# A change to a kernel

A Trainium2 kernel in raw Bass. Each change is traced through the code before it is run; then its result is given, and at the end why.

## The inputs

From the reference program:

~~~python
kernel_name = 'mk_flamingo_gated_d1_seqx_r4_9ecc74'
~~~

The reference program's inputs, by name, type and shape:

~~~text
x: float32 [16, 128, 512]
ctx_2048: float32 [16, 128, 512]
g_xattn: float32 [1]
g_ffn: float32 [1]
L0_xattn_Wq: float32 [128, 128]
L0_xattn_bq: float32 [128]
L0_xattn_Wk: float32 [128, 128]
L0_xattn_bk: float32 [128]
L0_xattn_Wv: float32 [128, 128]
L0_xattn_bv: float32 [128]
L0_xattn_Wo: float32 [128, 128]
L0_xattn_bo: float32 [128]
L0_ffn_gate_up_packed: int32 [2816, 64]
L0_ffn_gate_up_scales: float16 [4, 2816]
L0_ffn_down_packed: int32 [512, 176]
L0_ffn_down_scales: float16 [11, 512]
~~~

## The kernel

This version passes the check below. Parts that the changes do not touch are left out, as marked.

~~~python
from contextlib import ExitStack
import numpy as np
import concourse.bass as bass
from concourse import mybir
ALU = mybir.AluOpType
ACT = mybir.ActivationFunctionType
AXIS_X = mybir.AxisListType.X
F32 = mybir.dt.float32
F32R = mybir.dt.float32r
BF16 = mybir.dt.bfloat16
F16 = mybir.dt.float16
FP8E3 = mybir.dt.float8e3
U32 = mybir.dt.uint32
P = 128
B = 16
T = 512
HEADS = 8
KC = P // HEADS
ROT = KC // 2
KT = T // P
INNER = 1408
IT = INNER // P
GU = 2 * INNER // P
LN_EPS = 1e-5
RMS_EPS = 1e-6
SCORE_SCALE = KC ** -0.5
STACK = 64
PARTS = 3
MAX_ROWS = 2
OFF = -200.0
QUAD = 4
GROUP = 4
GU_WORDS, DN_WORDS = GU * T // 8, KT * INNER // 8
WORDS = GU_WORDS + DN_WORDS
PIECES = (slice(0, GU_WORDS // 2), slice(GU_WORDS // 2, GU_WORDS), slice(GU_WORDS, WORDS))
UNITS = 4
RING = 3
TILES = HEADS * KT
PER_SLOT = TILES // (UNITS * QUAD)
HALF_LOADS = 10
SPLIT_STORES = 2
def score_tiles(unit, slot):
    ahead, n = (2, 0) if unit == UNITS - 1 else (1, unit + 1)
    first = (n * QUAD + slot) * PER_SLOT
    return ahead, list(range(first, first + PER_SLOT))
def bank_before(at, n):
    return at - (RING if n >= RING else TILES - max(m for m in range(TILES) if m % RING == n) + n)
def turn_of(b, p):
    return b // 2 if isinstance(b, int) else (b - p) // 2
def attend(nc, d, keep):
    with ExitStack() as ctx:
        sb = lambda name, shape, dt: ctx.enter_context(nc.sbuf_tensor(name, shape, dt))
        ps = lambda name, shape, dt: ctx.enter_context(nc.psum_tensor(name, shape, dt))
        sem = lambda name: ctx.enter_context(nc.semaphore(name))
# ... lines 55 to 86 left out
        bias_o, gate_bias = sb("bias_o", [P, 1], F32), sb("gate_bias", [P, 1], F32)
        gate_in = sb("gate_in", [P, 2], F32)
        part_a, part_b = (sb(n, [P, WORDS], U32) for n in ("part_a", "part_b"))
        packed, sign = (probs[p][:].rearrange("p h k t -> p (h k t)").bitcast(U32)[:, 0:WORDS] for p in two)
# ... lines 91 to 98 left out
        misc_ps = ps("misc_ps", [P, T], F32)
        gates_in = sem("gates_in")
        weights_in = sem("weights_in")
        const_in = sem("const_in")
        packed_in = [sem(f"packed_in_{piece}") for piece in ("gate", "up", "down")]
        scales_in = sem("scales_in")
# ... lines 105 to 109 left out
        blank = sem("blank")
        consts = sem("consts")
        gated = sem("gated")
        loaded = [sem(f"loaded{p}") for p in two]
        cv_in = sem("cv_in")
# ... lines 115 to 125 left out
        rotated = sem("rotated")
        heads = sem("heads1")
        rests = sem("rests1")
        stored = [sem(f"stored{p}") for p in two]
# ... lines 130 to 155 left out
        WEIGHTS, CONSTS, BLANKS = 16 * 3, 16 * 8, 4
        CONSTS_BIAS, CONSTS_ONES, CONSTS_ALL = 5, 7, 8
# ... lines 158 to 163 left out
        with nc.Block() as block:
            def load_inputs(sp, b, p):
                sp.dma_start(xt[p][:], d["x"][bass.ds(b, 1)].rearrange("a p t -> (a p) t")).then_inc(loaded[p], 16)
                sp.dma_start(ct[p][:], d["ctx"][bass.ds(b, 1)].rearrange("a p t -> (a p) t")).then_inc(loaded[p], 16)
            def load_cv(sp, b):
                sp.dma_start(cv[:], d["ctx"][bass.ds(b, 1)].rearrange("a p t -> (a p) t")).then_inc(cv_in, 16)
            def store_split(sp, b, p):
                sp.wait_ge(rests, 2 * b + 2)
                for w in two:
                    rows = keep["qk_dram"][bass.ds(b, 1), :, :, w * ROT:(w + 1) * ROT].rearrange("a q h c s t -> (a q h) c (s t)")
                    sp.dma_start(rows, split[p][:, w].bitcast(F32).rearrange("p s t -> p (s t)")).then_inc(stored[p], 16)
            def load_half(sp, b, p, h):
                sp.wait_ge(stored[p], turn_of(b, p) * 16 * SPLIT_STORES + 16 * SPLIT_STORES)
                slots = slice(2 * h, 2 * h + 2)
                both = slice(0, 2 * KC)
                for stack, which, parts in ((q_stack, 0, ((0, 1, both), (2 * KC, 1, slice(0, 2 * KC, 2)))),
                                            (k_stack, 1, ((0, 2, slice(0, 2 * KC, 2)), (1, 2, slice(0, 2 * KC, 2)),
                                                          (2 * KC, 1, slice(1, 2 * KC, 2))))):
                    src = keep["qk_dram"][bass.ds(b, 1), which].rearrange("a (j two) c s t -> two (a c s) j t", two=2)
                    for odd in two:
                        for row, step, take in parts:
                            n = len(range(2 * KC)[take])
                            at = STACK * odd + row
                            rows = stack[p][at:at + (n - 1) * step + 1:step, :, :].bitcast(F32)
                            if which == 0:
                                rows = rows.rearrange("c (j two) t -> c j two t", two=2)[:, :, odd, :]
                            sp.dma_start(rows[:, slots, :], src[odd, take, slots, :]).then_inc(half_in[p][h], 16)
            def load_max(sp, b, p):
                sp.wait_ge(max_neg, b + 1)
                for r in range(MAX_ROWS):
                    row = P - MAX_ROWS + r
                    sp.dma_start(q_stack[p][row:row + 1, :, :].bitcast(F32).rearrange("a h t -> a (h t)"),
                                 neg_max[p][:, r, :].bitcast(F32)).then_inc(max_in[p], 16)
            def load_x(sp, b, p):
                sp.dma_start(x_res[p][:], d["x"][bass.ds(b, 1)].rearrange("a p t -> (a p) t")).then_inc(x_in[p], 16)
            def store_x(sp, b, p):
                sp.wait_ge(x_ok, b + 1)
                sp.dma_start(keep["x_dram"][bass.ds(b, 1)].rearrange("a p t -> (a p) t"), x_res[p][:]).then_inc(x_stored[p], 16)
            def sync_step(sp, b, p, left):
                if left and not starting(b, 1):
                    sp.wait_ge(st_done, b * TILES)
                    load_half(sp, b + 1, 1 - p, 1)
                if left:
                    sp.wait_ge(v_done, b + 1)
                    load_cv(sp, b + 1)
                if left >= 4:
                    sp.wait_ge(pass_done, b + 3)
                    load_inputs(sp, b + 4, p)
                if not starting(b, 2):
                    store_x(sp, b - 2, p)
                if left >= 2:
                    sp.wait_ge(st_done, b * TILES + TILES // 2)
                    load_half(sp, b + 2, p, 0)
                if left >= 3:
                    store_split(sp, b + 3, 1 - p)
                if not starting(b, 2):
                    sp.wait_ge(x_stored[p], turn_of(b, p) * 16)
                    load_x(sp, b, p)
                if left:
                    load_max(sp, b + 1, 1 - p)
            @block.sync
            def _(sp):
                load_inputs(sp, 0, 0)
                for n, name in enumerate(("g_xattn", "g_ffn")):
                    sp.dma_start(gate_in[:, n:n + 1], d[name].rearrange("(a n) -> a n", a=1).to_broadcast([P, 1])).then_inc(gates_in, 16)
                for out, name in ((wq, "wqT"), (wk, "wkT"), (bias, "qk_bias")):
                    sp.dma_start(out[:], d[name]).then_inc(weights_in, 16)
                load_inputs(sp, 1, 1)
                for out, name in ((cos, "cos"), (sin, "sin"), (wv, "wvT"), (keep["ident"], "ident"),
                                  (wo, "woT"), (other_rows, "other_rows")):
                    sp.dma_start(out[:], d[name]).then_inc(const_in, 16)
                sp.dma_start(bias_v[:], d["bv"].rearrange("(a n) -> a n", a=1).to_broadcast([P, P])).then_inc(const_in, 16)
                sp.dma_start(bias_o[:], d["bo"].rearrange("(p a) -> p a", a=1)).then_inc(const_in, 16)
                load_cv(sp, 0)
                for n in range(2):
                    rows = slice(n * INNER, (n + 1) * INNER)
                    sp.dma_start(packed[:, PIECES[n]].rearrange("p (t w) -> p t w", t=IT),
                                 d["gate_up_packed"][rows, :].rearrange("(t p) w -> p t w", p=P)).then_inc(packed_in[n], 16)
                sp.dma_start(packed[:, PIECES[2]].rearrange("p (t w) -> p t w", t=KT),
                             d["down_packed"].rearrange("(t p) w -> p t w", p=P)).then_inc(packed_in[2], 16)
                sp.dma_start(gu_sc16[:], d["gate_up_scales"].rearrange("g (t o) -> (g t) o", o=P)).then_inc(scales_in, 16)
                sp.dma_start(dn_sc16[:], d["down_scales"].rearrange("g (t o) -> (g t) o", o=P)).then_inc(scales_in, 16)
                for b in two:
                    sp.wait_ge(pass_done, b + 1)
                    load_inputs(sp, b + 2, b)
                sp.wait_ge(blank, BLANKS)
                store_split(sp, 0, 0)
                for h in two:
                    load_half(sp, 0, 0, h)
                store_split(sp, 1, 1)
                for h in two:
                    load_half(sp, 1, 1, h)
                store_split(sp, 2, 0)
                for b in two:
                    load_x(sp, b, b)
                load_max(sp, 0, 0)
                for b in two:
                    sync_step(sp, b, b, B - 1 - b)
                with sp.Fori(1, B // 2 - 2) as i:
                    for p in two:
                        sync_step(sp, i * 2 + p, p, 4)
                for b in range(B - 4, B):
                    sync_step(sp, b, b % 2, B - 1 - b)
                for b in (B - 2, B - 1):
                    store_x(sp, b, b % 2)
            def project_rot(pe, n, p, out):
                pe.wait_ge(normed, n + 1)
                pe.wait_ge(loaded[p], turn_of(n, p) * 32 + 32)
                for rows, w, x in ((halves[0], wq, xn), (halves[1], wk, ct)):
                    last = nc.tensor.matmul(out[rows], w[:, halves[0]], x[p][:], start=True, stop=True)
                last.then_inc(rot_done, 1)
            def project_pass(pe, n, p, out):
                for rows, w, x in ((halves[0], wq, xn), (halves[1], wk, ct)):
                    last = nc.tensor.matmul(out[rows], w[:, halves[1]], x[p][:], start=True, stop=True)
                last.then_inc(pass_done, 1)
            def project_v(pe, b):
                pe.wait_ge(cv_in, b * 16 + 16)
                for k in range(KT):
                    last = nc.tensor.matmul(misc_ps[:, k * P:(k + 1) * P], cv[:, k * P:(k + 1) * P], wv[:], start=True, stop=True)
                last.then_inc(v_done, 1)
            def score(pe, b, p, tiles):
                rows = slice(0, P - MAX_ROWS)
                for n in tiles:
                    head, qt = n // KT, n % KT
                    at = b * TILES + n
                    if n % (TILES // 2) == 0:
                        pe.wait_ge(half_in[p][n // (TILES // 2)], turn_of(b, p) * 16 * HALF_LOADS + 16 * HALF_LOADS)
                    if not (starting(b, 1) and n < RING):
                        pe.wait_ge(maxed, bank_before(at, n) + 1)
                    nc.tensor.matmul(s_ps[n % RING][:], q_stack[p][rows, head, qt * P:(qt + 1) * P],
                                     k_stack[p][rows, head // 2, :], start=True, stop=True).then_inc(scored, 1)
            def turn_max(pe, b, p):
                pe.wait_ge(maxed, b * TILES + TILES)
                pe.wait_ge(v_ready, b + 1)
                nc.tensor.transpose(misc_ps[0:HEADS * KT, 0:P], row_max[p][:].rearrange("p h k -> p (h k)"),
                                    keep["ident"][:]).then_inc(max_turned, 1)
            def values(pe, b, p, half, part):
                quad = half // 2
                at = b * UNITS + half
                kt = 2 * (half % 2) + part
                if part == 0:
                    pe.wait_ge(expd, (at + 1) * 2 * QUAD)
                    if half == 0:
                        pe.wait_ge(v_ready, b + 1)
                    if half % 2 == 0 and not (starting(b, 1) and quad == 0):
                        pe.wait_ge(pv_out, b * 2 + quad)
                for j in range(QUAD):
                    last = nc.tensor.matmul(pv_ps[2 * KC * j:2 * KC * (j + 1), :], v_ones[p][:, kt, quad * QUAD + j, :],
                                            probs[half % 2][:, j, part, :], start=(kt == 0), stop=(kt == KT - 1))
                if part == 1:
                    last.then_inc(pv_done, 1)
            def mix(pe, b):
                pe.wait_ge(quad_done, b * 2 + 2)
                nc.tensor.matmul(misc_ps[:], wo[:], heads_out[:], start=True, stop=True).then_inc(mixed, 1)
            def misc_free(pe, b):
                if starting(b, 2):
                    pe.wait_ge(max_neg, b + 1)
                else:
                    pe.wait_ge(attn_ok, b - 1)
            def tensor_step(pe, b, p, left):
                for unit in range(UNITS):
                    for slot in range(QUAD):
                        ahead, tiles = score_tiles(unit, slot)
                        if ahead > left:
                            tiles = []
                        score(pe, b + ahead, (p + ahead) % 2, tiles[:1])
                        if unit == 0 and slot == 0:
                            pe.wait_ge(max_in[p], (turn_of(b, p) + 1) * 16 * MAX_ROWS)
                        head = (unit // 2) * QUAD + slot
                        for k in range(2):
                            n = 2 * (unit * QUAD + slot) + k
                            if not (starting(b, 1) and n < RING):
                                pe.wait_ge(expd, bank_before(b * TILES + n, n) + 1)
                            kt = 2 * (unit % 2) + k
                            nc.tensor.matmul(st_ps[n % RING][:], k_stack[p][:, head // 2, kt * P:(kt + 1) * P],
                                             q_stack[p][:, head, :], start=True, stop=True).then_inc(st_done, 1)
                        score(pe, b + ahead, (p + ahead) % 2, tiles[1:])
                        if unit == UNITS - 1 and slot == 0 and left:
                            turn_max(pe, b + 1, 1 - p)
                        if slot % 2 and unit:
                            values(pe, b, p, unit - 1, slot // 2)
                        elif slot % 2 and not starting(b, 1):
                            values(pe, b - 1, 1 - p, UNITS - 1, slot // 2)
                        if unit == 0 and slot == 1 and left >= 3:
                            misc_free(pe, b)
                            project_rot(pe, b + 3, 1 - p, misc_ps)
                        if unit == 1 and slot == 0 and left >= 3:
                            pe.wait_ge(biased, 2 * b + 7)
                            project_pass(pe, b + 3, 1 - p, misc_ps)
                        if unit == 2 and slot == 0 and left:
                            if left >= 3:
                                pe.wait_ge(heads, 2 * b + 7)
                            else:
                                misc_free(pe, b)
                            project_v(pe, b + 1)
                        if unit == 3 and slot == 2 and not starting(b, 1):
                            if left:
                                pe.wait_ge(max_neg, b + 2)
                            else:
                                misc_free(pe, b)
                            mix(pe, b - 1)
            @block.tensor
            def _(pe):
                pe.wait_ge(weights_in, WEIGHTS)
                for n in range(3):
                    if n == 2:
                        pe.wait_ge(const_in, CONSTS)
                        project_v(pe, 0)
                        pe.wait_ge(heads, 1)
                    project_rot(pe, n, n % 2, first_banks[n][0])
                    project_pass(pe, n, n % 2, first_banks[n][1])
                pe.wait_ge(scales_f32, 2)
                nc.tensor.transpose(pv_ps[:, 0:KT * GU], gu_sc32[:], keep["ident"][0:KT * GU, 0:KT * GU]).then_inc(scales_t, 1)
                nc.tensor.transpose(pv_ps[:, KT * GU:KT * GU + IT * KT], dn_sc32[:],
                                    keep["ident"][0:IT * KT, 0:IT * KT]).then_inc(scales_t, 1)
                pe.wait_ge(heads, 5)
                score(pe, 0, 0, range(TILES))
                turn_max(pe, 0, 0)
                score(pe, 1, 1, range(TILES // UNITS))
                pe.wait_ge(scales_ok, 2)
                for b in two:
                    tensor_step(pe, b, b, B - 1 - b)
                with pe.Fori(1, B // 2 - 2) as i:
                    for p in two:
                        tensor_step(pe, i * 2 + p, p, 4)
                for b in range(B - 4, B):
                    tensor_step(pe, b, b % 2, B - 1 - b)
                for part in range(2):
                    values(pe, B - 1, 1, UNITS - 1, part)
                pe.wait_ge(attn_ok, B - 1)
                mix(pe, B - 1)
            def inverse_dev(act, n, p):
                act.wait_ge(stat, n * 2 + 2)
                nc.scalar.activation(rstd[p][:, 0:1], moments[p][:, 1:2], ACT.Ln, bias=eps[:]).then_inc(var_log, 1)
                act.wait_ge(var_log, n + 1)
                nc.scalar.activation(rstd[p][:, 1:2], rstd[p][:, 0:1], ACT.Exp, scale=-0.5).then_inc(dev, 1)
            def bias_rot(act, n, p, rot_ps):
                act.wait_ge(rot_done, n + 1)
                nc.scalar.activation(proj[p][:, 0], rot_ps, ACT.Identity, bias=bias[:, 0:1], scale=scale[:]).then_inc(biased, 1)
            def bias_pass(act, n, p, pass_ps):
                act.wait_ge(pass_done, n + 1)
                if not starting(n, 2):
                    act.wait_ge(rests, n * 2 - 3)
                nc.scalar.activation(proj[p][:, 1], pass_ps, ACT.Identity, bias=bias[:, 1:2], scale=scale[:]).then_inc(biased, 1)
            def head_pass(act, n, p, pass_ps):
                if not starting(n, 2):
                    act.wait_ge(stored[p], turn_of(n, p) * 16 * SPLIT_STORES)
                nc.scalar.activation(split[p][:, 1, 0], pass_ps, ACT.Identity, bias=bias[:, 1:2], scale=scale[:]).then_inc(heads, 1)
            def head_rot(act, n, p):
                act.wait_ge(rotated, n + 1)
                nc.scalar.activation(split[p][:, 0, 0], swap[p][:], ACT.Copy).then_inc(heads, 1)
            def quad_out(act, b, quad):
                act.wait_ge(pv_done, b * UNITS + 2 * quad + 2)
                if not (starting(b, 1) and quad == 0):
                    act.wait_ge(quad_done, b * 2 + quad)
                nc.scalar.activation(sums_of[:], pv_ps[:], ACT.Copy).then_inc(pv_out, 1)
            def quad_inverse(act, b, quad):
                act.wait_ge(sums_up, b * 2 + quad + 1)
                nc.scalar.activation(scale_of[:], scale_of[:], ACT.Ln).then_inc(logs, 1)
                act.wait_ge(logs, b * 2 + quad + 1)
                nc.scalar.activation(scale_of[:], scale_of[:], ACT.Exp, bias=other_rows[:, quad:quad + 1], scale=-1.0).then_inc(inverses, 1)
            def gate(act, b):
                act.wait_ge(mixed, b + 1)
                if not starting(b, 1):
                    act.wait_ge(x_ok, b)
                nc.scalar.activation(attn[:], misc_ps[:], ACT.Identity, bias=gate_bias[:], scale=keep["gates"][:, 0:1]).then_inc(attn_ok, 1)
            def scalar_step(act, b, p, left):
                first = starting(b, 1)
                for unit in range(UNITS):
                    done = (b - 1, 1) if unit == 1 else (b, 0)
                    for slot in range(QUAD):
                        if slot == 0 and unit % 2 and not (first and unit == 1):
                            quad_out(act, *done)
                        for k in range(2):
                            n = 2 * (unit * QUAD + slot) + k
                            act.wait_ge(st_done, b * TILES + n + 1)
                            if slot == 0 and k == 0 and not (first and unit < 2):
                                act.wait_ge(pv_done, b * UNITS + unit - 1)
                            nc.scalar.activation(probs[unit % 2][:, slot, k], st_ps[n % RING][:], ACT.Exp).then_inc(expd, 1)
                        if left >= 3:
                            if unit == 0 and slot == 2:
                                bias_rot(act, b + 3, 1 - p, misc_ps[:])
                            if unit == 1 and slot == 1:
                                bias_pass(act, b + 3, 1 - p, misc_ps[:])
                            if unit == 1 and slot == 2:
                                head_pass(act, b + 3, 1 - p, misc_ps[:])
                            if unit == 2 and slot == 0:
                                head_rot(act, b + 3, 1 - p)
                        if left >= 4 and unit == 2 and slot == 1:
                            inverse_dev(act, b + 4, p)
                        if slot == (3 if unit == 1 else 2) and unit % 2 and not (first and unit == 1):
                            quad_inverse(act, *done)
                        if slot == 3 and unit == 3 and not first:
                            gate(act, b - 1)
            @block.scalar
            def _(act):
                nc.scalar.preload_act_table_set("natural_log_exp_and_others")
                act.wait_ge(consts, CONSTS_BIAS)
                for n in two:
                    inverse_dev(act, n, n)
                for n in range(3):
                    bias_rot(act, n, n % 2, first_banks[n][0][:])
                    bias_pass(act, n, n % 2, first_banks[n][1][:])
                    head_pass(act, n, n % 2, first_banks[n][1][:])
                    head_rot(act, n, n % 2)
                    if n < 2:
                        inverse_dev(act, n + 2, n)
                    if n == 1:
                        act.wait_ge(scales_in, 32)
                        nc.scalar.activation(gu_sc32[:], gu_sc16[:], ACT.Copy, scale=4.0).then_inc(scales_f32, 1)
                        nc.scalar.activation(dn_sc32[:], dn_sc16[:], ACT.Copy, scale=4.0).then_inc(scales_f32, 1)
                act.wait_ge(gates_in, 32)
                nc.scalar.activation(keep["gates"][:], gate_in[:], ACT.Tanh).then_inc(gated, 1)
                nc.scalar.preload_act_table_set("natural_log_exp_and_others")
                act.wait_ge(consts, CONSTS_ALL)
                act.wait_ge(bits, 6 * len(PIECES))
                for b in two:
                    scalar_step(act, b, b, B - 1 - b)
                with act.Fori(1, B // 2 - 2) as i:
                    for p in two:
                        scalar_step(act, i * 2 + p, p, 4)
                for b in range(B - 4, B):
                    scalar_step(act, b, b % 2, B - 1 - b)
                quad_out(act, B - 1, 1)
                quad_inverse(act, B - 1, 1)
                gate(act, B - 1)
            def quad_scale(engine, tensor_tensor, b, quad):
                engine.wait_ge(inverses, b * 2 + quad + 1)
                if quad == 0:
                    if not starting(b, 1):
                        engine.wait_ge(mixed, b)
                    tensor_tensor(heads_out[:], sums_of[:], scale_of[:], ALU.mult).then_inc(quad_done, 1)
                else:
                    tensor_tensor(quad_out1[:], sums_of[:], scale_of[:], ALU.mult).then_inc(quad_up, 1)
                    engine.wait_ge(quad_up, b + 1)
                    engine.wait_ge(quad_done, b * 2 + 1)
                    tensor_tensor(heads_out[:], heads_out[:], quad_out1[:], ALU.add).then_inc(quad_done, 1)
            def residual(engine, tensor_tensor, b, p):
                engine.wait_ge(x_in[p], turn_of(b, p) * 16 + 16)
                engine.wait_ge(attn_ok, b + 1)
                tensor_tensor(x_res[p][:], x_res[p][:], attn[:], ALU.add).then_inc(x_ok, 1)
            def statistics(dve, n, p):
                dve.wait_ge(loaded[p], turn_of(n, p) * 32 + 32)
                nc.vector.bn_stats(stats[p][:], xt[p][:]).then_inc(stat, 1)
                dve.wait_ge(stat, n * 2 + 1)
                dve.sem_inc(passed, 1)
                nc.vector.bn_aggr(moments[p][:], stats[p][:]).then_inc(stat, 1)
            def normalise(dve, n, p):
                dve.wait_ge(dev, n + 1)
                if not starting(n, 2):
                    dve.wait_ge(pass_done, n - 1)
                nc.vector.tensor_scalar(xn[p][:], xt[p][:], moments[p][:, 0:1], rstd[p][:, 1:2], ALU.subtract,
                                        ALU.mult).then_inc(normed, 1)
            def find_partners(dve, n, p):
                dve.wait_ge(biased, n * 2 + 1)
                if not starting(n, 2):
                    dve.wait_ge(rests, n * 2 - 2)
                dve.sem_inc(passed, 1)
                nc.vector.stream_shuffle(swap[p][:], proj[p][:, 0], partner).then_inc(swapped, 1)
            def take_v(dve, b, p):
                dve.wait_ge(v_done, b + 1)
                if not starting(b, 2):
                    dve.wait_ge(pv_done, b * UNITS - UNITS)
                for q in two:
                    quad = slice(q * QUAD, (q + 1) * QUAD)
                    last = nc.vector.tensor_tensor(
                        v_ones[p][:, :, quad, v_cols[q]], misc_ps[:].rearrange("p (k h c) -> p k h c", k=KT, c=KC)[:, :, quad, :],
                        bias_v[:].rearrange("p (h c) -> p h c", c=KC)[:, quad, :].unsqueeze(1).to_broadcast([P, KT, QUAD, KC]),
                        ALU.add)
                last.then_inc(v_ready, 1)
            def maxima(dve, b, p, tiles):
                for n in tiles:
                    head, qt = n // KT, n % KT
                    dve.wait_ge(scored, b * TILES + n + 1)
                    if n == 0 and not starting(b, 2):
                        dve.wait_ge(max_turned, b - 1)
                    nc.vector.tensor_reduce(row_max[p][:, head, qt:qt + 1], s_ps[n % RING][:], AXIS_X,
                                            ALU.max).then_inc(maxed, 1)
            def negate(dve, b, p):
                dve.wait_ge(max_turned, b + 1)
                if not starting(b, 2):
                    dve.wait_ge(max_in[p], turn_of(b, p) * 16 * MAX_ROWS)
                head, rest = neg_max[p][:, 0, :], neg_max[p][:, 1, :]
                nc.vector.tensor_scalar(head, misc_ps[0:HEADS * KT, 0:P], -1.0, None, ALU.mult).then_inc(max_head, 1)
                dve.wait_ge(max_head, b + 1)
                nc.vector.scalar_tensor_tensor(rest, misc_ps[0:HEADS * KT, 0:P], -1.0, head.bitcast(F32), ALU.mult,
                                               ALU.subtract).then_inc(max_neg, 1)
            def quad_sums(dve, b, quad):
                dve.wait_ge(pv_out, b * 2 + quad + 1)
                dve.sem_inc(passed, 1)
                nc.vector.stream_shuffle(scale_of[:], sums_of[:], spread[quad]).then_inc(sums_up, 1)
            def take_apart(dve, n):
                w = PIECES[n]
                dve.wait_ge(packed_in[n], 16)
                nc.vector.tensor_scalar(part_a[:, w], packed[:, w], 0x07070707, 3, ALU.bitwise_and,
                                        ALU.logical_shift_left).then_inc(bits, 1)
                nc.vector.tensor_scalar(sign[:, w], packed[:, w], 0x08080808, 4, ALU.bitwise_and,
                                        ALU.logical_shift_left).then_inc(bits, 1)
                nc.vector.tensor_scalar(part_b[:, w], packed[:, w], 0x70707070, 1, ALU.bitwise_and,
                                        ALU.logical_shift_right).then_inc(bits, 1)
                dve.wait_ge(bits, 6 * n + 3)
                nc.vector.tensor_tensor(part_a[:, w], part_a[:, w], sign[:, w], ALU.bitwise_or).then_inc(bits, 1)
                nc.vector.tensor_scalar(packed[:, w], packed[:, w], 0x80808080, None, ALU.bitwise_and).then_inc(bits, 1)
                dve.wait_ge(bits, 6 * n + 5)
                nc.vector.tensor_tensor(part_b[:, w], part_b[:, w], packed[:, w], ALU.bitwise_or).then_inc(bits, 1)
            def nibble_values(dve, n):
                vals, rows, part_of, piece, odd = parts_of_values[n]
                by = (part_a, part_b)[odd][:, PIECES[piece]].bitcast(FP8E3).rearrange("p (t c) -> p t c", t=part_of)
                first = rows.start - (IT if piece == 1 else 0)
                nc.vector.tensor_copy(vals[:, rows, odd, :], by[:, first:first + rows.stop - rows.start, :]).then_inc(vals_ok, 1)
            def vector_step(dve, b, p, left):
                for unit in range(UNITS):
                    done = (b - 1, 1) if unit == 1 else (b, 0)
                    for slot in range(QUAD):
                        ahead, tiles = score_tiles(unit, slot)
                        if ahead <= left:
                            maxima(dve, b + ahead, (p + ahead) % 2, tiles)
                        if not left and unit * QUAD + slot < len(parts_of_values):
                            nibble_values(dve, unit * QUAD + slot)
                        if unit == 0 and slot == 3 and left >= 3:
                            find_partners(dve, b + 3, 1 - p)
                        if unit % 2 and slot == 0 and not (starting(b, 1) and unit == 1):
                            quad_sums(dve, *done)
                        if unit == 1 and slot == 3 and left >= 4:
                            statistics(dve, b + 4, p)
                        if unit == 2 and slot == 1 and left:
                            take_v(dve, b + 1, 1 - p)
                        if unit == 3 and slot == 0 and left:
                            negate(dve, b + 1, 1 - p)
                        if unit == 3 and slot == 2 and left >= 4:
                            normalise(dve, b + 4, p)
            @block.vector
            def _(dve):
                nc.vector.memset(eps[:], LN_EPS).then_inc(consts, 1)
                nc.vector.memset(scale[halves[0], :], SCORE_SCALE).then_inc(consts, 1)
                nc.vector.memset(scale[halves[1], :], 1.0).then_inc(consts, 1)
                statistics(dve, 0, 0)
                dve.wait_ge(weights_in, WEIGHTS)
                dve.wait_ge(consts, 3)
                for column in two:
                    nc.vector.tensor_scalar(bias[:, column:column + 1], bias[:, column:column + 1], scale[:], None,
                                            ALU.mult).then_inc(consts, 1)
                normalise(dve, 0, 0)
                statistics(dve, 1, 1)
                for p in two:
                    nc.vector.memset(v_ones[p][:], 1.0).then_inc(consts, 1)
                normalise(dve, 1, 1)
                for n in range(3):
                    find_partners(dve, n, n % 2)
                    dve.wait_ge(const_in, CONSTS)
                    dve.wait_ge(swapped, n + 1)
                    nc.vector.tensor_tensor(swap[n % 2][:], swap[n % 2][:], sin[:], ALU.mult).then_inc(sine, 1)
                    if n == 0:
                        take_apart(dve, n)
                        dve.wait_ge(const_in, CONSTS)
                        dve.wait_ge(consts, CONSTS_ONES)
                        take_v(dve, 0, 0)
                    if n < 2:
                        statistics(dve, n + 2, n)
                        normalise(dve, n + 2, n)
                    if n:
                        take_apart(dve, n)
                dve.wait_ge(scales_t, 2)
                nc.vector.tensor_copy(keep["gu_sc"][:].rearrange("p g t -> p (g t)"), pv_ps[:, 0:KT * GU]).then_inc(scales_ok, 1)
                nc.vector.tensor_copy(keep["dn_sc"][:].rearrange("p g t -> p (g t)"), pv_ps[:, KT * GU:KT * GU + IT * KT]).then_inc(scales_ok, 1)
                maxima(dve, 0, 0, range(TILES))
                negate(dve, 0, 0)
                dve.wait_ge(gated, 1)
                nc.vector.tensor_tensor(gate_bias[:], bias_o[:], keep["gates"][:, 0:1], ALU.mult).then_inc(consts, 1)
                maxima(dve, 1, 1, range(TILES // UNITS))
                for b in two:
                    vector_step(dve, b, b, B - 1 - b)
                with dve.Fori(1, B // 2 - 2) as i:
                    for p in two:
                        vector_step(dve, i * 2 + p, p, 4)
                for b in range(B - 4, B):
                    vector_step(dve, b, b % 2, B - 1 - b)
                quad_sums(dve, B - 1, 1)
                quad_scale(dve, nc.vector.tensor_tensor, B - 1, 1)
                residual(dve, nc.vector.tensor_tensor, B - 1, 1)
            def rotate(pool, n, p):
                pool.wait_ge(swapped, n + 1)
                nc.gpsimd.tensor_tensor(proj[p][:, 0], proj[p][:, 0], cos[:], ALU.mult).then_inc(cosine, 1)
                if not starting(n, 3):
                    nc.gpsimd.tensor_tensor(swap[p][:], swap[p][:], sin[:], ALU.mult).then_inc(sine, 1)
                pool.wait_ge(cosine, n + 1)
                pool.wait_ge(sine, n + 1)
                nc.gpsimd.tensor_tensor(swap[p][:], swap[p][:], proj[p][:, 0], ALU.add).then_inc(rotated, 1)
            def rest_pass(pool, n, p):
                pool.wait_ge(heads, n * 2 + 1)
                nc.gpsimd.tensor_tensor(split[p][:, 1, 1], proj[p][:, 1], split[p][:, 1, 0].bitcast(F32),
                                        ALU.subtract).then_inc(rests, 1)
            def rest_rot(pool, n, p):
                pool.wait_ge(heads, n * 2 + 2)
                nc.gpsimd.tensor_tensor(split[p][:, 0, 1], swap[p][:], split[p][:, 0, 0].bitcast(F32),
                                        ALU.subtract).then_inc(rests, 1)
            def pool_step(pool, b, p, left):
                if not starting(b, 2):
                    residual(pool, nc.gpsimd.tensor_tensor, b - 2, p)
                if left >= 3:
                    rotate(pool, b + 3, 1 - p)
                    rest_pass(pool, b + 3, 1 - p)
                if not starting(b, 1):
                    quad_scale(pool, nc.gpsimd.tensor_tensor, b - 1, 1)
                if left >= 3:
                    rest_rot(pool, b + 3, 1 - p)
                quad_scale(pool, nc.gpsimd.tensor_tensor, b, 0)
            @block.gpsimd
            def _(pool):
                for tile in q_stack:
                    nc.gpsimd.memset(tile[:].bitcast(F32), 0.0).then_inc(blank, 1)
                for tile in k_stack:
                    nc.gpsimd.memset(tile[:].bitcast(F32), 1.0).then_inc(blank, 1)
                pool.wait_ge(const_in, CONSTS)
                for n in range(3):
                    rotate(pool, n, n % 2)
                    rest_pass(pool, n, n % 2)
                    rest_rot(pool, n, n % 2)
                for b in two:
                    pool_step(pool, b, b, B - 1 - b)
                with pool.Fori(1, B // 2 - 2) as i:
                    for p in two:
                        pool_step(pool, i * 2 + p, p, 4)
# ... lines 687 to 689 left out
AHEAD = 4
TILES_W = GU + KT * -(-IT // KT)
def feed_forward(nc, d, keep):
    with ExitStack() as ctx:
        sb = lambda name, shape, dt: ctx.enter_context(nc.sbuf_tensor(name, shape, dt))
        ps = lambda name, shape, dt: ctx.enter_context(nc.psum_tensor(name, shape, dt))
        sem = lambda name: ctx.enter_context(nc.semaphore(name))
        two = range(2)
        groups = B // GROUP
        ORDER = [k for bank in ((IT - 2) % 2, (IT - 1) % 2) for k in (2 * bank, 2 * bank + 1)]
# ... lines 700 to 717 left out
        xg_in = [sem(f"xg_in{p}") for p in two]
        consts = sem("consts3")
        stat = sem("stat3")
        dev = sem("dev3")
        inv = sem("inv3")
        normed = sem("normed3")
        turned = sem("turned3")
        heads = sem("heads3")
        rests = sem("rests3")
        gu_done = sem("gu_done")
# ... lines 728 to 747 left out
        LOOPED = GU // AHEAD
        STATS, LN, TURN, BEHIND = (LOOPED - 1) * AHEAD, LOOPED * AHEAD, GU, GU + 6
        def source(t):
            if isinstance(t, int) and t >= GU:
                row, g0, n = chunks[t - GU]
                return n, [dn_vals[:, row, o, g0 * 64:(g0 + n) * 64] for o in range(2)], dn_sc[:, g0:g0 + n, row]
            return (KT, [gu_vals[:, bass.ds(t, 1), o, :].rearrange("p a c -> p (a c)") for o in range(2)],
                    gu_sc[:, :, bass.ds(t, 1)].rearrange("p g a -> p (g a)"))
        def place(kind, t):
            if isinstance(t, int) and t >= GU:
                row, g0, n = chunks[t - GU]
                return keep["dn_" + kind][:, g0:g0 + n, row * P:(row + 1) * P]
            return keep["gu_" + kind][:, :, bass.ds(t * P, P)]
        def scale_tile(tensor_tensor, t, p):
            n, vals, scales = source(t)
            for odd in range(2):
                out = wtile[p][:, 0:n * P].rearrange("p (g c two) -> p g c two", g=n, two=2)[:, :, :, odd]
                last = tensor_tensor(out, vals[odd].rearrange("p (g c) -> p g c", g=n),
                                     scales.unsqueeze(2).to_broadcast([P, n, P // 2]), ALU.mult)
            last.then_inc(w_scaled[0 if p == 0 else 1], 1)
        with nc.Block() as block:
            @block.sync
            def _(sp):
                def load(g, p):
                    sp.dma_start(xg[p][:], keep["x_dram"][bass.ds(g * GROUP, GROUP)].rearrange("j p t -> p j t")).then_inc(xg_in[p], 16)
                def store(g):
                    for j in range(GROUP):
                        sp.wait_ge(y_ok, g * GROUP + j + 1)
                        sp.dma_start(d["out"][bass.ds(g * GROUP + j, 1)].rearrange("a p t -> (a p) t"), y_out[:, j]).then_inc(stored, 16)
# ... lines 777 to 789 left out
            def weight_rest(dve, t, p):
                dve.wait_ge(w_heads, t + 1)
                nc.vector.tensor_tensor(place("rest", t), wt_ps[p][:, 0:source(t)[0], :], place("head", t).bitcast(F32),
                                        ALU.subtract).then_inc(w_rests, 1)
                if p == 0 and not (isinstance(t, int) and t + AHEAD >= TILES_W):
                    scale_tile(nc.vector.tensor_tensor, t + AHEAD, p)
            def statistics(dve, g, i, p):
                dve.wait_ge(xg_in[p], i * 16 + 16)
                for j in range(GROUP):
                    nc.vector.bn_stats(stats[:, j, :], xg[p][:, j, :]).then_inc(stat, 1)
                for j in range(GROUP):
                    dve.wait_ge(stat, g * 8 + j + 1)
                    nc.vector.bn_aggr(moments[:, j, :], stats[:, j, :]).then_inc(stat, 1)
            def normalise(dve, g, p):
                dve.wait_ge(dev, g + 1)
                nc.vector.reciprocal(rstd[:, 1, :], rstd[:, 0, :]).then_inc(inv, 1)
                dve.wait_ge(inv, g + 1)
                for j in range(GROUP):
                    nc.vector.tensor_scalar(xn[:, j, :], xg[p][:, j, :], moments[:, j, 0:1], rstd[:, 1, j:j + 1],
                                            ALU.subtract, ALU.mult).then_inc(normed, 1)
            def input_rests(dve, g, part):
                for n in (2 * part, 2 * part + 1):
                    k = ORDER[n]
                    dve.wait_ge(heads, g * 8 + 2 * n + 2)
                    nc.vector.tensor_tensor(x_rest[:, k], gu_ps[k // 2][:, k % 2], x_head[:, k].bitcast(F32),
                                            ALU.subtract).then_inc(rests, 1)
            def vector_group(dve, i, p, last):
                g = i * 2 + p
                for t in range(IT):
# ... lines 819 to 826 left out
                    if t == IT // 2 and not last:
                        statistics(dve, g + 1, i + p, 1 - p)
                        normalise(dve, g + 1, 1 - p)
                    if t == IT - 2 and not last:
                        input_rests(dve, g + 1, 0)
                if not last:
                    input_rests(dve, g + 1, 1)
                for j in range(GROUP):
# ... lines 835 to 837 left out
                    dve.wait_ge(scaled, at * 2 + 1)
                    nc.vector.tensor_scalar(rms[:, 2, j:j + 1], rms[:, 2, j:j + 1], keep["gates"][:, 1:2], None,
                                            ALU.mult).then_inc(scaled, 1)
                    dve.wait_ge(scaled, at * 2 + 2)
# ... lines 842 to 844 left out
            def _(dve):
                nc.vector.memset(eps[:, 0:1], LN_EPS).then_inc(consts, 1)
                nc.vector.memset(eps[:, 1:2], RMS_EPS).then_inc(consts, 1)
                scale_tile(nc.vector.tensor_tensor, 0, 0)
                with dve.Fori(0, LOOPED - 1) as i:
                    for p in range(AHEAD):
                        weight_rest(dve, i * AHEAD + p, p)
                for t in range((LOOPED - 1) * AHEAD, TILES_W):
                    if t == STATS:
                        statistics(dve, 0, 0, 0)
                    if t == LN:
                        normalise(dve, 0, 0)
                    if t == TURN:
                        for part in two:
# ... lines 859 to 868 left out
            def weight_head(act, t, p):
                act.wait_ge(w_turned, t + 1)
                nc.scalar.activation(place("head", t), wt_ps[p][:, 0:source(t)[0], :], ACT.Copy).then_inc(w_heads, 1)
            @block.gpsimd
            def _(pool):
                def step(t, p):
                    if not (isinstance(t, int) and t < AHEAD):
                        pool.wait_ge(w_turned, t - AHEAD + 1)
                    scale_tile(nc.gpsimd.tensor_tensor, t, p)
# ... lines 878 to 885 left out
            def deviations(act, g):
                act.wait_ge(stat, g * 8 + 8)
                nc.scalar.activation(rstd[:, 0, :], moments[:, :, 1], ACT.Sqrt, bias=eps[:, 0:1]).then_inc(dev, 1)
            def input_heads(act, g, part):
                for n in (2 * part, 2 * part + 1):
                    k = ORDER[n]
                    act.wait_ge(turned, g * KT + n + 1)
                    nc.scalar.activation(x_head[:, k], gu_ps[k // 2][:, k % 2], ACT.Copy).then_inc(heads, 1)
                    nc.scalar.activation(x_bf16[:, k], gu_ps[k // 2][:, k % 2], ACT.Copy).then_inc(heads, 1)
            def scalar_group(act, g, last):
                for t in range(IT):
# ... lines 897 to 908 left out
                if not last:
                    input_heads(act, g + 1, 1)
                nc.scalar.preload_act_table_set("sqrt_and_others")
                if not (isinstance(g, int) and g == 0):
                    act.wait_ge(stored, g * 16 * GROUP)
# ... lines 914 to 922 left out
            def _(act):
# ... lines 924 to 926 left out
                for t in range(LOOPED * AHEAD, TILES_W):
                    if t == LN:
                        act.wait_ge(consts, 2)
                        deviations(act, 0)
                    if t == TURN:
# ... lines 932 to 938 left out
            def turn_weight(pe, t, p):
                rounds = t // AHEAD if isinstance(t, int) else (t - p) // AHEAD
                pe.wait_ge(w_scaled[0 if p == 0 else 1], rounds + 1 if p == 0 else rounds * (AHEAD - 1) + p)
                if not (isinstance(t, int) and t < AHEAD):
                    pe.wait_ge(w_rests, t - AHEAD + 1)
                for k in range(source(t)[0]):
                    last = nc.tensor.transpose(wt_ps[p][:, k, :], wtile[p][:, k * P:(k + 1) * P], keep["ident"][:])
                last.then_inc(w_turned, 1)
            def gate_up(pe, g, t):
                at = g * IT + t
                if t == 0:
                    pe.wait_ge(heads, g * 8 + 8)
                    pe.wait_ge(rests, g * 4 + 4)
                elif t > 1:
# ... lines 953 to 977 left out
            def turn_inputs(pe, g, part):
                if part == 0:
                    pe.wait_ge(normed, g * GROUP + GROUP)
                for k in ORDER[2 * part:2 * part + 2]:
                    for j in range(GROUP):
                        last = nc.tensor.transpose(gu_ps[k // 2][:, k % 2, j * P:(j + 1) * P], xn[:, j, k * P:(k + 1) * P],
                                                   keep["ident"][:])
                    last.then_inc(turned, 1)
# ... lines 986 to 1019 left out
def build(nc, d):
    with ExitStack() as ctx:
        sb = lambda name, shape, dt: ctx.enter_context(nc.sbuf_tensor(name, shape, dt))
        keep = {
# ... lines 1024 to 1029 left out
            "x_stored": [ctx.enter_context(nc.semaphore(f"x_stored{p}")) for p in range(2)],
            "gates": sb("gates", [P, 2], F32),
            "qk_dram": nc.dram_tensor("qk_scratch", [B, 2, HEADS, KC, 2, T], F32).ap(),
            "x_dram": nc.dram_tensor("x_scratch", [B, P, T], F32).ap(),
# ... lines 1034 to 1042 left out
def kernel(**inputs):
# ... lines 1044 to 1054 left out
    arrays = {
# ... lines 1056 to 1061 left out
        "cos": np.tile(cos, (2 * HEADS, 1)).astype(np.float32), "sin": np.tile(sin, (2 * HEADS, 1)).astype(np.float32),
# ... lines 1063 to 1065 left out
    d = {name: nc.dram_tensor(name + "_dram", v.shape, mybir.dt.from_np(v.dtype), kind="ExternalInput").ap()
         for name, v in arrays.items()}
    d["out"] = nc.dram_tensor("out_dram", (B, P, T), F32, kind="ExternalOutput").ap()
# ... lines 1069 to 1072 left out
~~~

## The check

Each version is built for the chip and then run in the instruction-level simulator with its race detector on. The run must end, and the outputs must be finite and agree with the reference within bounds. A version can fail by a data race, a semaphore race, a deadlock, NaN or inf, wrong values, a read of memory that it has not written, or a refusal by the build. The simulator fills memory that was never written with NaN and refuses most reads of bytes that still belong to an earlier tile.

## Change 1, to the kernel above

~~~diff
--- before.py
+++ after.py
@@ -253,10 +253,10 @@
                 store_split(sp, 1, 1)
                 for h in two:
                     load_half(sp, 1, 1, h)
-                store_split(sp, 2, 0)
                 for b in two:
                     load_x(sp, b, b)
                 load_max(sp, 0, 0)
+                store_split(sp, 2, 0)
                 for b in two:
                     sync_step(sp, b, b, B - 1 - b)
                 with sp.Fori(1, B // 2 - 2) as i:
@@ -376,10 +376,11 @@
                 nc.tensor.transpose(pv_ps[:, 0:KT * GU], gu_sc32[:], keep["ident"][0:KT * GU, 0:KT * GU]).then_inc(scales_t, 1)
                 nc.tensor.transpose(pv_ps[:, KT * GU:KT * GU + IT * KT], dn_sc32[:],
                                     keep["ident"][0:IT * KT, 0:IT * KT]).then_inc(scales_t, 1)
-                pe.wait_ge(heads, 5)
+                pe.wait_ge(heads, 3)
                 score(pe, 0, 0, range(TILES))
                 turn_max(pe, 0, 0)
                 score(pe, 1, 1, range(TILES // UNITS))
+                pe.wait_ge(heads, 5)
                 pe.wait_ge(scales_ok, 2)
                 for b in two:
                     tensor_step(pe, b, b, B - 1 - b)
@@ -465,16 +466,17 @@
                     bias_rot(act, n, n % 2, first_banks[n][0][:])
                     bias_pass(act, n, n % 2, first_banks[n][1][:])
                     head_pass(act, n, n % 2, first_banks[n][1][:])
+                    if n == 2:
+                        act.wait_ge(gates_in, 32)
+                        nc.scalar.activation(keep["gates"][:], gate_in[:], ACT.Tanh).then_inc(gated, 1)
+                        nc.scalar.preload_act_table_set("natural_log_exp_and_others")
                     head_rot(act, n, n % 2)
-                    if n < 2:
-                        inverse_dev(act, n + 2, n)
                     if n == 1:
+                        for later in (2, 3):
+                            inverse_dev(act, later, later % 2)
                         act.wait_ge(scales_in, 32)
                         nc.scalar.activation(gu_sc32[:], gu_sc16[:], ACT.Copy, scale=4.0).then_inc(scales_f32, 1)
                         nc.scalar.activation(dn_sc32[:], dn_sc16[:], ACT.Copy, scale=4.0).then_inc(scales_f32, 1)
-                act.wait_ge(gates_in, 32)
-                nc.scalar.activation(keep["gates"][:], gate_in[:], ACT.Tanh).then_inc(gated, 1)
-                nc.scalar.preload_act_table_set("natural_log_exp_and_others")
                 act.wait_ge(consts, CONSTS_ALL)
                 act.wait_ge(bits, 6 * len(PIECES))
                 for b in two:
@@ -608,26 +610,26 @@
                 for p in two:
                     nc.vector.memset(v_ones[p][:], 1.0).then_inc(consts, 1)
                 normalise(dve, 1, 1)
-                for n in range(3):
+                def partners_sine(n):
                     find_partners(dve, n, n % 2)
                     dve.wait_ge(const_in, CONSTS)
                     dve.wait_ge(swapped, n + 1)
                     nc.vector.tensor_tensor(swap[n % 2][:], swap[n % 2][:], sin[:], ALU.mult).then_inc(sine, 1)
-                    if n == 0:
-                        take_apart(dve, n)
-                        dve.wait_ge(const_in, CONSTS)
-                        dve.wait_ge(consts, CONSTS_ONES)
-                        take_v(dve, 0, 0)
-                    if n < 2:
-                        statistics(dve, n + 2, n)
-                        normalise(dve, n + 2, n)
-                    if n:
-                        take_apart(dve, n)
+                partners_sine(0)
+                for n in range(len(PIECES)):
+                    take_apart(dve, n)
+                dve.wait_ge(consts, CONSTS_ONES)
+                take_v(dve, 0, 0)
+                partners_sine(1)
+                for n in (2, 3):
+                    statistics(dve, n, n % 2)
+                    normalise(dve, n, n % 2)
                 dve.wait_ge(scales_t, 2)
                 nc.vector.tensor_copy(keep["gu_sc"][:].rearrange("p g t -> p (g t)"), pv_ps[:, 0:KT * GU]).then_inc(scales_ok, 1)
                 nc.vector.tensor_copy(keep["dn_sc"][:].rearrange("p g t -> p (g t)"), pv_ps[:, KT * GU:KT * GU + IT * KT]).then_inc(scales_ok, 1)
                 maxima(dve, 0, 0, range(TILES))
                 negate(dve, 0, 0)
+                partners_sine(2)
                 dve.wait_ge(gated, 1)
                 nc.vector.tensor_tensor(gate_bias[:], bias_o[:], keep["gates"][:, 0:1], ALU.mult).then_inc(consts, 1)
                 maxima(dve, 1, 1, range(TILES // UNITS))
~~~

### Trace

1. The hunks, in order.
 - Sync queue: `store_split(sp, 2, 0)` moves behind `load_x` for batches 0 and 1 and `load_max(sp, 0, 0)`. It touches `split[0]`, `qk_dram`, `stored[0]`, `x_res`, `q_stack[0]` rows 126 and 127, `max_in[0]`.
 - TensorE: the wait before `score(pe, 0, 0, ...)` drops from `heads` 5 to 3; `heads` 5 now stands before `scales_ok`. Banks: `s_ps`, `st_ps`, `first_banks`.
 - ScalarE: the `Tanh` on `gate_in` and its table preload move between `head_pass(2)` and `head_rot(2)`; `inverse_dev` 2 and 3 both run after `head_rot(1)`.
 - VectorE: `partners_sine` 0, all three `take_apart`, `take_v(0)`, `partners_sine(1)`, statistics and normalise of 2 and 3, the scale copies, `maxima(0)`, `negate(0)`, `partners_sine(2)`, then `gate_bias`.

2. Values of `heads`. ScalarE increments: `head_pass(0)` 1, `head_rot(0)` 2, `head_pass(1)` 3, `head_rot(1)` 4, `head_pass(2)` 5, `head_rot(2)` 6. The increments sit on one FIFO engine. `heads >= 3` therefore says that the bias and head reads of the projection banks for n = 0 and 1 are over; it says nothing of n = 2.

3. Can `score(0)` overwrite a bank that ScalarE still reads for n = 2? `score` writes `s_ps[0..2]`; the n = 2 projection writes `first_banks[2]`, read by `bias_rot`, `bias_pass` and `head_pass`. If `first_banks[2]` holds an `s_ps` bank, this is a data race. If it lies in `st_ps`, the first later writer is `tensor_step(0)`, behind the relocated `pe.wait_ge(heads, 5)`. The definition of `first_banks` is left out. The printed `pe.wait_ge(heads, 1)` before project 2 suggests reuse of a bank of n = 0, without telling which family. `pv_ps` is unlikely: the scale transposes write it after project 2 with no wait on `head_pass(2)`. The new pair of thresholds fits `st_ps` for n = 2, but no printed line closes it. This remains the open risk.

4. Does VectorE's front part proceed? `partners_sine(0)` needs `biased` 1 and `const_in`. `take_apart(0..2)` needs `packed_in[0..2]`, whose loads precede every pass wait on the sync queue. The inner waits are `bits` 3, 5, then 9, 11, then 15, 17, reached by VectorE's own increments; the slices of `PIECES` are disjoint. `take_v(0)` needs `v_done` 1; TensorE issues `project_v(0)` after projecting only 0 and 1 and waiting for constants and `cv_in`. The removed second `const_in` wait is covered by the one inside `partners_sine(0)`, and `CONSTS_ONES` stays.

5. Is there a cycle in statistics? `partners_sine(1)` needs `biased` 3, from `bias_rot(1)`, which follows `head_rot(0)`. `head_rot(0)` needs `rotated` 1, from Pool after `swapped` 1 and `sine` 1. `head_rot(1)` needs `sine` 2, given before `statistics(2)`. ScalarE then reaches `inverse_dev(2)`, waiting for `stat` 6. `statistics(2)` gives 5 and 6 after `loaded[0]` 64, whose load follows `pass_done` 1. `normalise(2)` waits for `dev` 3, then `statistics(3)` gives `stat` 8, `inverse_dev(3)` gives `dev` 4, and `normalise(3)` goes on. Thus ScalarE's pair alternates with VectorE's. The `rstd` parities are overwritten only after `stat` 6 and 8, which VectorE issues behind the normalise reads of batches 0 and 1. No cycle.

6. TensorE to the scale copies: project 2 needs `normed` 3, `loaded[0]` 64 and `heads` 1, all available. `scales_f32` 2 comes after `inverse_dev(3)`. The transposes give `scales_t` 2; VectorE copies out and reaches `maxima(0)`. TensorE's `heads` 3 is already met.

7. Does `load_max` before `store_split(2)` block? `load_max(0)` waits for `max_neg` 1, from `negate(0)`, from `turn_max(0)`: `maxed` 32 and `v_ready` 1. The scores need `half_in[0][0]` and `[1]`, loaded earlier on the sync queue after `stored[0]` 32. Before `load_max`, the queue also passes `store_split(1)`, needing `rests` 4 from Pool after `heads` 4. Nothing on this path needs `rests` 5, so the sync queue advances.

8. The third batch after `negate(0)`: `partners_sine(2)` needs `biased` 5 and `rests` 2. `biased` 5 comes from `bias_rot(2)` after `rot_done` 3. `bias_pass(2)` needs `rests` 1; `head_pass(2)` needs `stored[0]` 32. All exist before `max_neg`. VectorE gives `swapped` 3 and `sine` 3; Pool gives `rotated` 3; ScalarE's `head_rot(2)` gives `heads` 6; Pool gives `rests` 5 and 6; `store_split(2)` then goes. `swap[0]` is overwritten only after `rests` 2, which follows the old `head_rot(0)` read through `heads` 2. The old `proj[0][:, 0]` was freed by `rotated` 1 before ScalarE passed `head_rot(0)`.

9. Could `sine` be met by a different increment? VectorE makes 1 to 3. Pool's own first increment is in `rotate(3)`, after Pool's wait for `sine` 3 in `rotate(2)`. Similarly, ScalarE's `stored[0]` 32 cannot be helped by store 2, because that store needs `heads` 5 and 6 first.

10. The gates: VectorE waits for `gated` 1 after `partners_sine(2)`. `Tanh` needs only `gates_in` 32 and precedes `head_rot(2)`, so there is no cycle. `consts` 8 follows from `gate_bias`, before ScalarE's `CONSTS_ALL`. After the preload, `head_rot(2)` uses only `Copy`, which the Trainium skill's ScalarE page lists among the filler in every set.

11. TensorE after `score(0)`: `score(1)` covers tiles 0 to 7. Tile 0 waits for `maxed` 32 - 2 + 1 = 31; tile 3 for 35 - 3 + 1 = 33, supplied by `maxima(1)`. It can stall until `gated`, which does not depend on TensorE beyond project 2. Then `heads` 5 and `scales_ok` 2 are met. `tensor_step(0)` asks for `max_in[0]` 32, two loads of 16, which `load_max(0)` provides. `project_rot(3)` into `misc_ps` waits for `max_neg` 1 and `normed` 4.

12. Memory of the moved loads. `load_x` writes `x_res[0]` and `x_res[1]` earlier; their first printed use is `residual`, behind `x_in`. Any shared bytes would be in left-out lines. `load_max` writes rows 126 and 127 after all scores of batch 0, which read rows 0 to 125. `load_half(2, 0, 0)` in the first step still asks for `stored[0]` 64 and `st_done` 16, and `store_split(2)` precedes it on the queue.

13. Weighing. Deadlock and semaphore order close in steps 4 to 11; values are unchanged because the same operations run on the same data. The riskiest new access is `score(0)` writing `s_ps` behind only `heads` 3. For `st_ps` placement, the moved `pe.wait_ge(heads, 5)` closes the later overwrite; the placement itself is unseen. Should it lie in `s_ps`, a data race would come first. The split into 3 and 5 makes safe banks likelier, so the forecast is a pass with that reservation.

Verdict before the run: it passes the check (chance of passing: 73 in 100).

### Result

The version passed the check.

## Why change 1 passed

A near version deadlocked:

~~~text
DeadlockException: Deadlock detected!
simulate(): machine quiescent with 17 timeline(s) still parked — deadlock:
  core 0 I-108: parked on SemWait { wait: SyncWait { sync_type: semaphore, id: 133, ant_name: Some("rests1"), wait_mode: sem_ge_imm, wait_value: Some(4), wait_reg: None }, receive_overhead_ns: 0 }
  core 0 I-2449: parked on SemWait { wait: SyncWait { sync_type: semaphore, id: 120, ant_name: Some("stat"), wait_mode: sem_ge_imm, wait_value: Some(6), wait_reg: None }, receive_overhead_ns: 8 }
[cut]
~~~

From that version to this one:

~~~diff
--- before.py
+++ after.py
@@ -472,7 +472,7 @@
                         nc.scalar.preload_act_table_set("natural_log_exp_and_others")
                     head_rot(act, n, n % 2)
-                    if n < 2:
-                        inverse_dev(act, n + 2, n)
                     if n == 1:
+                        for later in (2, 3):
+                            inverse_dev(act, later, later % 2)
                         act.wait_ge(scales_in, 32)
                         nc.scalar.activation(gu_sc32[:], gu_sc16[:], ACT.Copy, scale=4.0).then_inc(scales_f32, 1)
~~~

The easiest break is a cycle between ScalarE and VectorE over `stat` and `biased`. After change 1 VectorE runs `partners_sine(1)` before `statistics(2)`. `find_partners` for n = 1 needs `biased` 3, which only `bias_rot(1)` gives. `inverse_dev(2)` needs `stat` 2·2 + 2 = 6, which only `statistics(2)` completes.

This version calls `inverse_dev` inside `if n == 1:`, `for later in (2, 3):`, after `head_rot(1)`, so `bias_rot(1)` is already issued. VectorE passes, completes `statistics(2)`, and the pair alternates: `dev` 3, `normalise(2)`, `stat` 8, `dev` 4.

The near version kept `if n < 2: inverse_dev(act, n + 2, n)`. For n = 0 ScalarE then stops on `stat` 6 ahead of `bias_rot(1)`, while VectorE stands ahead of `statistics(2)`. I-2449, parked on `stat` ≥ 6, matches only `inverse_dev(2)` among the printed waits. I-108, on `rests1` ≥ 4, is likely `store_split(1)`, a consequence: `heads` never gets past 2. The `biased` wait falls in the cut part.

In the kernel before the change the same ScalarE lines were safe because VectorE ran `statistics(2)` in its n = 0 trip, before `find_partners` for n = 1. The deciding rule comes from the code: in-order streams must not each wait on an increment behind the other's wait. A chip was not run.

The trace in hindsight. Step 5 decided it: it placed `bias_rot(1)` ahead of `inverse_dev(2)`, and `sine` 2 ahead of `statistics(2)`, so both engines advance. Recounted, `stat` 6 and 8, `dev` 3 and 4, `loaded[0]` 64, and the `maxed` values 31 and 33 are right.

Step 3 rested on the left-out `first_banks`, and step 13's "makes safe banks likelier" is a guess. Step 13 ranked that bank question above the `stat` cycle, which the near version shows to be the place that breaks. The pass settles for the simulator that the lowered `heads` 3 wait causes no bank race; the placement itself is still not printed. The trace named no certain second fault.

To carry over. When a prologue's work is reordered on one engine, check each wait on the partner engine against the new order, listing what stands behind that wait in its queue. Here, `inverse_dev(2)` may only stand after the `bias_rot(1)` that VectorE now needs before `statistics(2)`.
